# A change to a kernel

A Trainium2 kernel in raw Bass. Each change is traced through the code before it is run; then its result is given, and at the end why.

## The inputs

From the reference program:

~~~python
kernel_name = 'mk_macaron_d1_jaxref_r8_4e8ae1'
~~~

The reference program's inputs, by name, type and shape:

~~~text
L0_attn_x: float32 [4, 512, 128]
L0_attn_in_proj_w: float32 [512, 128]
L0_attn_conv_w: float32 [256, 1, 4]
L0_attn_conv_b: float32 [256]
L0_attn_x_proj_w: float32 [40, 256]
L0_attn_dt_proj_w: float32 [256, 8]
L0_attn_dt_proj_b: float32 [256]
L0_attn_A_log: float32 [256, 16]
L0_attn_D: float32 [256]
L0_attn_out_proj_w: float32 [128, 256]
L0_ffn_gate_w: float32 [8, 128]
L0_ffn_w1: float32 [8, 512, 128]
L0_ffn_w2: float32 [8, 128, 512]
L0_ffn_w3: float32 [8, 512, 128]
~~~

## The kernel

This version passes the check below. Parts that the changes do not touch are left out, as marked.

~~~python
from contextlib import ExitStack
import concourse.bass as bass
from concourse import mybir
B, L, H = 4, 512, 128
TILES = L // 128
F, E = 512, 8
FC = F // 128
DI, DS, DC, DR = 256, 16, 4, 8
DH = DI // 128
LN_EPS = 1e-5
JITTER = 2 * 0.01
BC_ROWS = 96
RING_A = 4
STATE_POSITIONS = 2.25
RING_H = 5
def schedule():
    between = {}
    def put(at, *steps):
        between.setdefault(int(at), []).extend(steps)
    for b in range(1, B):
        put(0, ("norm", "in", b), ("turn", "in", b))
    put(1, ("gate", "in", 0))
    for b in range(B):
        put(3 + b, ("gate_turn", "in", b))
    def mixer(b, at, free):
        put(at, ("post", 1, b), ("norm", "mid", b))
        put(at + 2, ("turn", "mid", b))
        at = max(at + 3, free - 3)
        put(at, ("in_proj", b, 0))
        put(at + 1, ("in_proj", b, 1), ("conv", b))
        at = max(at + 2, free + 1)
        put(at, ("in_proj", b, 2))
        put(at + 1, ("in_proj", b, 3))
        put(at + 2, ("x_dbl", b))
        put(at + 3, ("dt_proj", b, 0))
        put(at + 4, ("dt_proj", b, 1), ("softplus", b))
        at += 6
        put(at, ("decays", b, 0))
        put(at + 1, ("drive", b, 0))
        at += 1
        for s in range(DS):
            x = at + s * STATE_POSITIONS
            if s % 2 == 0 and s + 2 < DS:
                put(x + 1, ("decays", b, s // 2 + 1))
            put(x, ("scan", b, s, 0))
            put(x + STATE_POSITIONS / 3, ("scan", b, s, 1))
            if s + 1 < DS:
                put(x + 2 * STATE_POSITIONS / 3, ("drive", b, s + 1))
            put(x + 2 * STATE_POSITIONS / 3, ("read", b, s))
        at = int(at + DS * STATE_POSITIONS) + 1
        put(at, ("out_proj", b), ("norm", "out", b))
        put(at + 2, ("turn", "out", b))
        put(at + 3, ("gate", "out", b))
        put(at + 6, ("gate_turn", "out", b))
        return at, at + 7
    steps, jobs = [("norm", "in", 0), ("turn", "in", 0)], []
    left = {1: [(1, b, e) for b in range(B) for e in range(E)],
            2: [(2, b, e) for b in range(B) for e in range(E)]}
    at, free, ready = 0, 0, {}
    owed = []
    def pay(n):
        for _ in range(min(n, len(owed))):
            steps.append(owed.pop(0))
    while left[1] or left[2]:
        k = len(jobs)
        can = left[2] and ready.get(left[2][0][1], 10 ** 9) <= at
        if can and (not left[1] or jobs[-1][0] == 1):
            job = left[2].pop(0)
        elif left[1]:
            job = left[1].pop(0)
        else:
            pay(FC + 1)
            for p in sorted(p for p in between if p <= at):
                steps += between.pop(p)
            at += 1
            continue
        jobs.append(job)
        for f in range(FC):
            if job[:2] == (1, 0) and f == 0:
                steps.append(("split", job[2]))
            steps.append(("up", k, f))
            pay(2 if f == 0 else 1)
            for p in sorted(p for p in between if p <= at):
                steps += between.pop(p)
            at += 1
        owed += [("spread", k)] + [("down", k, f) for f in range(FC)]
        if job[2] == E - 1:
            if job[0] == 1:
                free, ready[job[1]] = mixer(job[1], at + FC, free)
            else:
                put(at + FC, ("post", 2, job[1]))
    pay(FC + 1)
    for p in sorted(between):
        steps += between[p]
    return steps, jobs
def macaron_kernel(nc: bass.Bass, x, w13, w2, gate, in_proj, vecs, a_log, x_proj, dt_proj, out_proj,
                   ident, pick, rank, out):
    fp32, fp32r, bf16 = mybir.dt.float32, mybir.dt.float32r, mybir.dt.bfloat16
    ALU, ACT, AX = mybir.AluOpType, mybir.ActivationFunctionType, mybir.AxisListType
    STEPS, JOBS = schedule()
    SCRATCH_STAGES = ("turn", "gate", "gate_turn", "spread", "post", "in_proj", "x_dbl", "dt_proj",
                      "out_proj")
    USE, NORM, GATE, HALVED = {}, {}, {}, {}
# ... lines 104 to 112 left out
    LAST_JOB = {(ffn, b): k for k, (ffn, b, e) in enumerate(JOBS)}
    ADDS = [sum(1 for j in JOBS[:k + 1] if j[2]) for k in range(len(JOBS))]
    POSTS = [s for s in STEPS if s[0] == "post"]
    ctx = ExitStack()
    with ctx:
        def sb(name, shape, dt=fp32):
            return ctx.enter_context(nc.sbuf_tensor(name, shape, dt))
        def bank(name, shape=(128, 512), dt=fp32):
            return ctx.enter_context(nc.psum_tensor(name, list(shape), dt))
        def sem(name):
            return ctx.enter_context(nc.semaphore(name))
# ... lines 124 to 130 left out
        vec = sb("vec", [128, DH, DC + 3])
# ... lines 132 to 150 left out
        wt = sb("wt", [3 * E, B, L], bf16)
        spread = sb("spread", [128, 2, L])
        scaled = sb("scaled", [128, 2, L])
        ysum = sb("ysum", [128, 2, L])
        GT = B * TILES
# ... lines 156 to 168 left out
        silu_z = sb("silu_z", [128, DH, L])
        dt = sb("dt", [128, DH, L])
        dtu = sb("dtu", [128, DH, L])
        y = sb("y", [128, DH, L])
        drive = sb("drive", [128, DH, L])
        state = sb("state", [128, DH, L])
        prod = sb("prod", [128, 2, DH, L])
        decay = sb("decay", [128, RING_A, DH * L])
        bc = sb("bc", [BC_ROWS, L], bf16)
        staged = decay
        dt_x, sp_exp, sp_one, sp_ln = drive, state, prod[:, 0], prod[:, 1]
        sp_diff, sp_den = dt, y
        bc_rest = prod[0:BC_ROWS, 0, 0, :]
        dt_low = prod[0:DR, 0, 1, :]
        bc_mid = prod[:, 1, 0, :].bitcast(bf16)[0:BC_ROWS, 0:L]
        ps_a = [bank(f"ps_a{i}") for i in range(2)]
        ps_b = [bank(f"ps_b{i}") for i in range(2)]
        ps_down = bank("ps_down")
        ps_B = bank("ps_B")
        ps_C = bank("ps_C")
        scratch = bank("scratch")
        scratch_bf = scratch[:, :].bitcast(bf16)
        x_in = [sem(f"x_in{b}") for b in range(B)]
        consts_in = sem("consts_in")
# ... lines 193 to 203 left out
        scratch_ready = sem("scratch_ready")
        scratch_read = sem("scratch_read")
        x_hi_done = sem("x_hi_done")
        gate_gap = sem("gate_gap")
        gate_exp = sem("gate_exp")
        gate_done = sem("gate_done")
        up_done = sem("up_done")
        act_done = sem("act_done")
        h_done = sem("h_done")
        down_done = sem("down_done")
        scaled_done = sem("scaled_done")
        added = sem("added")
        conv_done = sem("conv_done")
        u_done = sem("u_done")
        dt_low_done = sem("dt_low_done")
        bc_hi_done = sem("bc_hi_done")
        bc_done = sem("bc_done")
        sp_abs_done = sem("sp_abs_done")
        sp_exp_done = sem("sp_exp_done")
        sp_one_done = sem("sp_one_done")
        sp_ln_done = sem("sp_ln_done")
        dt_done = sem("dt_done")
        mamba_set = sem("mamba_set")
        decay_done = sem("decay_done")
        B_done = sem("B_done")
# ... lines 229 to 231 left out
        prod_done = sem("prod_done")
        y_added = sem("y_added")
        gated = sem("gated")
        dve_chain = sem("dve_chain")
        pool_chain = sem("pool_chain")
        N_CONSTS = 10
        block = ctx.enter_context(nc.Block())
        def rows(name, b):
            return res[:, b * TILES:(b + 1) * TILES, :]
        def tile(ap, j):
            return ap[:, j * 128:(j + 1) * 128]
        @block.sync
        def _(sp):
            xv = x.rearrange("(t p) h -> p t h", p=128)
            ov = out.rearrange("(t p) h -> p t h", p=128)
            def load_w13(e):
                if e >= RING_A:
                    sp.wait_ge(w_lo_done, e - RING_A + 1)
                sp.dma_start(staged[:, e % RING_A, :], w13[:, e, :]).then_inc(w13_in[e % RING_A], 16)
            sp.dma_start(rows(res, 0), xv[:, 0:TILES, :]).then_inc(x_in[0], 16)
            load_w13(0)
            sp.dma_start(eye[:, :], ident).then_inc(consts_in, 16)
            sp.dma_start(gate_sb[:, :], gate).then_inc(consts_in, 16)
            sp.dma_start(pick_sb[:, :], pick).then_inc(consts_in, 16)
            sp.dma_start(rank_sb[:, :], rank).then_inc(consts_in, 16)
            load_w13(1)
            sp.dma_start(w2_sb[:, 0], w2[:, 0]).then_inc(w2_in[0], 16)
            load_w13(2)
            load_w13(3)
            for e in range(1, E):
                sp.dma_start(w2_sb[:, e], w2[:, e]).then_inc(w2_in[e], 16)
                if e + 3 < E:
                    load_w13(e + 3)
            for b in range(B):
                sp.wait_ge(scratch_read, USE["post", 2, b] + 1)
                sp.dma_start(ov[:, b * TILES:(b + 1) * TILES, :], rows(res, b)).then_inc(out_done, 16)
            sp.wait_ge(out_done, 16 * B)
        @block.gpsimd
        def _(pool):
            nc.gpsimd.memset(mhalf[:, :], -0.5).then_inc(pool_chain, 1)
            pool.wait_ge(pool_chain, 1)
            chain = [1]
            def norm(kind, b):
                n = NORM["norm", kind, b]
                pool.wait_ge(norm_stats, n + 1)
                nc.gpsimd.tensor_scalar(rstd[:, :], mv[:, :, 1], LN_EPS, None, ALU.add).then_inc(pool_chain, 1)
                chain[0] += 1
                pool.wait_ge(pool_chain, chain[0])
                nc.gpsimd.tensor_tensor(rstd[:, :], rstd[:, :], mhalf[:, :], ALU.pow).then_inc(norm_rstd, 1)
            def down(k, f):
                ffn, b, e = JOBS[k]
                if f < FC - 1 or e == 0:
                    return
                n = ADDS[k]
                pool.wait_ge(scaled_done, k + 1)
                if n > 1:
                    pool.wait_ge(added, n - 1)
                nc.gpsimd.tensor_tensor(ysum[:, ffn - 1, :], ysum[:, ffn - 1, :], scaled[:, n % 2, :],
                                        ALU.add).then_inc(added, 1)
            def read(b, s):
                n = b * DS + s
                pool.wait_ge(prod_done, n + 1)
                if n:
                    pool.wait_ge(y_added, n)
                nc.gpsimd.tensor_tensor(y[:, :, :], y[:, :, :], prod[:, n % 2], ALU.add).then_inc(y_added, 1)
            stages = {"norm": norm, "down": down, "read": read}
            for stage, *which in STEPS:
                if stage in stages:
                    stages[stage](*which)
        @block.scalar
        def _(sc):
            xv = x.rearrange("(t p) h -> p t h", p=128)
            for b in range(1, B):
                sc.dma_start(rows(res, b), xv[:, b * TILES:(b + 1) * TILES, :]).then_inc(x_in[b], 16)
            for dst, src in ((vec, vecs), (a_neg, a_log), (in_w, in_proj), (x_w, x_proj), (dt_w, dt_proj),
                             (out_w, out_proj)):
                at = (slice(None),) * len(dst.shape)
                sc.dma_start(dst[at], src).then_inc(consts_in, 16)
            def split(e):
                sc.wait_ge(w13_in[e % RING_A], 16 * (e // RING_A + 1))
                nc.scalar.activation(w13_hi[:, e, :], staged[:, e % RING_A, :], ACT.Copy).then_inc(w_hi_done, 1)
                if e == 1:
                    sc.wait_ge(consts_in, 16 * (N_CONSTS))
                    nc.scalar.activation(a_neg[:, :, :], a_neg[:, :, :], ACT.Exp).then_inc(a_exp, 1)
            def turn(kind, b):
                n = USE["turn", kind, b]
                sc.wait_ge(scratch_ready, n + 1)
                if kind == "mid":
                    nc.scalar.activation(xm[:, :], scratch[:, :], ACT.Copy).then_inc(scratch_read, 1)
                else:
                    nc.scalar.activation(x_hi[:, b, :], scratch[:, :], ACT.Copy).then_inc(x_hi_done, 1)
            def gate(kind, b):
                n = GATE["gate", kind, b]
                t = GT if kind == "in" else TILES
                sc.wait_ge(gate_gap, n + 1)
                nc.scalar.activation(expo[:, :, 0:t, :], gap[:, :, 0:t, :], ACT.Exp, scale=-1.0).then_inc(gate_exp, 1)
            def gate_turn(kind, b):
                sc.wait_ge(scratch_ready, USE["gate_turn", kind, b] + 1)
                nc.scalar.activation(wt[:, b, :], scratch_bf[0:3 * E, 0:L], ACT.Copy).then_inc(scratch_read, 1)
            def up(k, f):
                g = k * FC + f
                sc.wait_ge(up_done, g + 1)
                if g >= 2:
                    sc.wait_ge(h_done, g - 1)
                nc.scalar.activation(act[:, g % 2, :], ps_a[g % 2][:, :], ACT.Silu).then_inc(act_done, 1)
            def spread_(k):
                sc.wait_ge(scratch_ready, USE["spread", k] + 1)
                if k >= 2:
                    sc.wait_ge(scaled_done, k - 1)
                nc.scalar.activation(spread[:, k % 2, :], scratch[:, :], ACT.Copy).then_inc(scratch_read, 1)
            def in_proj_(b, i):
                sc.wait_ge(scratch_ready, USE["in_proj", b, i] + 1)
                if i < DH:
                    if b:
                        sc.wait_ge(conv_done, DH * b)
                    nc.scalar.activation(xs[:, i, DC - 1:], scratch[:, :], ACT.Copy).then_inc(scratch_read, 1)
                else:
                    if b:
                        sc.wait_ge(gated, b)
                    nc.scalar.activation(silu_z[:, i - DH, :], scratch[:, :], ACT.Silu).then_inc(scratch_read, 1)
            def conv_(b):
                for i in range(DH):
                    sc.wait_ge(conv_done, DH * b + i + 1)
                    nc.scalar.activation(u[:, i, :], u[:, i, :], ACT.Silu,
                                         bias=vec[:, i, DC:DC + 1]).then_inc(u_done, 1)
            def x_dbl(b):
                sc.wait_ge(scratch_ready, USE["x_dbl", b] + 1)
                if b:
                    sc.wait_ge(y_added, DS * b)
                nc.scalar.activation(dt_low[:, :], scratch[BC_ROWS:BC_ROWS + DR, :], ACT.Copy).then_inc(dt_low_done, 1)
                if b:
                    sc.wait_ge(B_done, DS * b)
                    sc.wait_ge(C_done, DS * b)
                nc.scalar.activation(bc[:, :], scratch[0:BC_ROWS, :], ACT.Copy).then_inc(bc_hi_done, 1)
            def softplus(b):
                sc.wait_ge(sp_abs_done, b + 1)
                nc.scalar.activation(sp_exp[:, :, :], sp_exp[:, :, :], ACT.Exp).then_inc(sp_exp_done, 1)
                sc.wait_ge(sp_one_done, b + 1)
                nc.scalar.activation(sp_ln, sp_one, ACT.Ln).then_inc(sp_ln_done, 1)
            def decays(b, w):
                sc.wait_ge(dt_done, b + 1)
                if b == 0 and w == 0:
                    sc.wait_ge(w_lo_done, E)
                    sc.wait_ge(a_neg_done, 1)
                for s in (2 * w, 2 * w + 1):
                    n = b * DS + s
                    if n >= RING_A:
                        sc.wait_ge(scan_done, DH * (n - RING_A + 1))
                    for i in range(DH):
                        nc.scalar.activation(decay[:, n % RING_A, i * L:(i + 1) * L], dt[:, i, :], ACT.Exp,
                                             scale=a_neg[:, i, s:s + 1]).then_inc(decay_done, 1)
            stages = {"split": split, "turn": turn, "gate": gate, "gate_turn": gate_turn, "up": up,
                      "spread": spread_, "in_proj": in_proj_, "conv": conv_, "x_dbl": x_dbl,
# ... lines 385 to 389 left out
        def _(pe):
            pe.wait_ge(consts_cast, 1)
            def begin(*step):
                n = USE[step]
                if n:
                    pe.wait_ge(scratch_read, n)
                return n
            def turn(kind, b):
                begin("turn", kind, b)
                pe.wait_ge(norm_done, NORM["norm", kind, b] + 1)
                rows_ = xm[:, :].rearrange("p (t h) -> p t h", h=H) if kind == "mid" else normed
                for j in range(TILES):
                    last = nc.tensor.transpose(tile(scratch, j), rows_[:, j, :], eye[:, :])
                last.then_inc(scratch_ready, 1)
            def gate_(kind, b):
                begin("gate", kind, b)
                batches = range(B) if kind == "in" else (b,)
                for m, bb in enumerate(batches):
                    for j in range(TILES):
                        c = (m * TILES + j) * E
                        for n, (xx, gg) in enumerate(((x_hi, gate_hi), (x_hi, gate_lo), (x_lo, gate_hi))):
                            last = nc.tensor.matmul(scratch[:, c:c + E], tile(xx[:, bb, :], j), gg[:, :],
                                                    start=(n == 0), stop=(n == 2))
                last.then_inc(scratch_ready, 1)
            def gate_turn(kind, b):
                begin("gate_turn", kind, b)
                pe.wait_ge(gate_done, (GATE["gate", kind, 0 if kind == "in" else b]) + 1)
                t = b * TILES if kind == "in" else 0
                for j in range(TILES):
                    last = nc.tensor.transpose(tile(scratch_bf[0:3 * E, :], j),
                                               wparts[:, t + j, :, :].rearrange("p c e -> p (c e)"), eye_bf[:, :])
                last.then_inc(scratch_ready, 1)
            def up(k, f):
                ffn, b, e = JOBS[k]
                g = k * FC + f
                if (ffn, b) == (1, 0) and f == 0:
                    pe.wait_ge(w_lo_done, e + 1)
                if e == 0 and f == 0:
                    pe.wait_ge(scratch_read, USE["turn", "in" if ffn == 1 else "out", b] + 1)
                if g >= 2:
                    pe.wait_ge(h_done, g - 1)
                for bank_, at in ((ps_a[g % 2], f * 128), (ps_b[g % 2], F + f * 128)):
                    hi, lo = w13_hi[:, e, at:at + 128], w13_lo[:, e, at:at + 128]
                    nc.tensor.matmul(bank_[:, :], hi, x_hi[:, b, :], start=True, stop=False)
                    nc.tensor.matmul(bank_[:, :], hi, x_lo[:, b, :], start=False, stop=False)
                    last = nc.tensor.matmul(bank_[:, :], lo, x_hi[:, b, :], start=False, stop=True)
                last.then_inc(up_done, 1)
            def spread_(k):
                ffn, b, e = JOBS[k]
                begin("spread", k)
                nc.tensor.matmul(scratch[:, :], pick_bf[0:3 * E, 32 + e:33 + e].broadcast_to([3 * E, 128]),
                                 wt[:, b, :], start=True, stop=True).then_inc(scratch_ready, 1)
            def down(k, f):
                ffn, b, e = JOBS[k]
                g = k * FC + f
                if f == 0:
                    if (ffn, b) == (1, 0):
                        pe.wait_ge(w2_in[e], 16)
                    if k:
                        pe.wait_ge(scaled_done, k)
                pe.wait_ge(h_done, g + 1)
                nc.tensor.matmul(ps_down[:, :], w2_sb[:, e, f, :], h[:, g % RING_H, :],
                                 start=(f == 0), stop=(f == FC - 1)).then_inc(down_done, 1)
            def post(ffn, b):
                begin("post", ffn, b)
                pe.wait_ge(added, ADDS[LAST_JOB[ffn, b]])
                for j in range(TILES):
                    last = nc.tensor.transpose(tile(scratch, j), tile(ysum[:, ffn - 1, :], j), eye[:, :])
                last.then_inc(scratch_ready, 1)
            def in_proj_(b, i):
                begin("in_proj", b, i)
                if b == 0 and i == 0:
                    pe.wait_ge(consts_in, 16 * (N_CONSTS))
                nc.tensor.matmul(scratch[:, :], tile(in_w, i), xm[:, :], start=True, stop=True).then_inc(scratch_ready, 1)
            def x_dbl(b):
                begin("x_dbl", b)
                pe.wait_ge(u_done, DH * (b + 1))
                for i in range(DH):
                    last = nc.tensor.matmul(scratch[0:BC_ROWS + DR, :], x_w[:, i, :], u[:, i, :],
                                            start=(i == 0), stop=(i == DH - 1))
                last.then_inc(scratch_ready, 1)
            def dt_proj_(b, i):
                begin("dt_proj", b, i)
                pe.wait_ge(dt_low_done, b + 1)
                nc.tensor.matmul(scratch[:, :], tile(dt_w, i), dt_low[:, :], start=True, stop=True)\
                    .then_inc(scratch_ready, 1)
            def drive_(b, s):
                n = b * DS + s
                pe.wait_ge(bc_done, b + 1)
                if n:
                    pe.wait_ge(drive_done, n)
                nc.tensor.matmul(ps_B[:, :], pick_bf[0:BC_ROWS, s:s + 1].broadcast_to([BC_ROWS, 128]), bc[:, :],
                                 start=True, stop=True).then_inc(B_done, 1)
            def read(b, s):
                n = b * DS + s
                if n:
                    pe.wait_ge(prod_done, n)
                nc.tensor.matmul(ps_C[:, :], pick_bf[0:BC_ROWS, DS + s:DS + s + 1].broadcast_to([BC_ROWS, 128]),
                                 bc[:, :], start=True, stop=True).then_inc(C_done, 1)
            def out_proj_(b):
                begin("out_proj", b)
                pe.wait_ge(gated, b + 1)
                for j in range(TILES):
                    for i in range(DH):
                        last = nc.tensor.matmul(tile(scratch, j), tile(y[:, i, :], j), out_w[:, i, :],
                                                start=(i == 0), stop=(i == DH - 1))
                last.then_inc(scratch_ready, 1)
# ... lines 497 to 503 left out
        def _(dve):
            chain = [0]
            def then(instruction):
                chain[0] += 1
                instruction.then_inc(dve_chain, 1)
                dve.wait_ge(dve_chain, chain[0])
            TT, TS, STT = nc.vector.tensor_tensor, nc.vector.tensor_scalar, nc.vector.scalar_tensor_tensor
# ... lines 511 to 514 left out
            then(nc.vector.tensor_copy(gate_hi[:, :], gate_sb[:, :]))
            TT(gate_lo[:, :], gate_sb[:, :], gate_hi[:, :].bitcast(fp32), ALU.subtract).then_inc(consts_cast, 1)
            def split(e):
                dve.wait_ge(w_hi_done, e + 1)
                TT(w13_lo[:, e, :], staged[:, e % RING_A, :], w13_hi[:, e, :].bitcast(fp32),
                   ALU.subtract).then_inc(w_lo_done, 1)
                if e == 1:
                    dve.wait_ge(a_exp, 1)
                    TS(a_neg[:, :, :], a_neg[:, :, :], -1.0, None, ALU.mult).then_inc(a_neg_done, 1)
            def norm(kind, b):
                n = NORM["norm", kind, b]
                xx = rows(res, b)
                if kind == "in":
                    dve.wait_ge(x_in[b], 16)
                else:
                    dve.wait_ge(scratch_read, USE[("post", 1, b) if kind == "mid" else ("out_proj", b)] + 1)
                for j in range(TILES):
                    last = nc.vector.bn_stats(stats[:, j, :], xx[:, j, :])
# ... lines 533 to 537 left out
                if kind == "mid":
                    dst = xm[:, :].rearrange("p (t h) -> p t h", h=H)
                    if b:
                        dve.wait_ge(scratch_ready, USE["in_proj", b - 1, 2 * DH - 1] + 1)
                else:
                    dst = normed
                    others = [s[1:] for s in STEPS if s[0] == "norm" and s[1] != "mid"]
                    at = others.index((kind, b))
                    if at:
                        dve.wait_ge(scratch_ready, USE[("turn",) + tuple(others[at - 1])] + 1)
                for j in range(TILES):
                    last = TS(dst[:, j, :], xx[:, j, :], mv[:, j, 0:1], rstd[:, j:j + 1], ALU.subtract, ALU.mult)
                last.then_inc(norm_done, 1)
            def turn(kind, b):
                if kind == "mid":
                    return
                dve.wait_ge(x_hi_done, HALVED["turn", kind, b] + 1)
                TT(x_lo[:, b, :], scratch[:, :], x_hi[:, b, :].bitcast(fp32), ALU.subtract).then_inc(scratch_read, 1)
            def gate_(kind, b):
                n = GATE["gate", kind, b]
                use = USE["gate", kind, b]
                t = GT if kind == "in" else TILES
                def each(ap):
                    return ap.unsqueeze(2).broadcast_to([128, t, E])
                sco, siz, tmp, fst = score[:, 0:t, :], keep[:, 1, 0:t, :], gtmp[:, 0:t, :], first[:, 0:t]
                rnk = rank_sb[:, :].unsqueeze(1).broadcast_to([128, t, E])
                dve.wait_ge(scratch_ready, use + 1)
                nc.vector.tensor_copy(sco.rearrange("p t e -> p (t e)"), scratch[:, 0:t * E]).then_inc(scratch_read, 1)
                dve.wait_ge(scratch_read, use + 1)
                STT(siz, sco, -1.0, sco, ALU.mult, ALU.max)
                for i in range(2):
# ... lines 569 to 600 left out
                if n:
                    former = [s for s in STEPS if s[0] == "gate_turn"]
                    former = former[former.index(("gate_turn", kind, b)) - 1]
                    dve.wait_ge(scratch_ready, USE[former] + 1)
                then(TT(w, hot[:, 0, 0:t, :], hot[:, 1, 0:t, :], ALU.add))
                then(nc.vector.tensor_copy(wparts[:, 0:t, 0, :], w))
                then(TT(tmp, w, wparts[:, 0:t, 0, :], ALU.subtract))
                then(nc.vector.tensor_copy(wparts[:, 0:t, 1, :], tmp))
                TT(wparts[:, 0:t, 2, :], tmp, wparts[:, 0:t, 1, :], ALU.subtract).then_inc(gate_done, 1)
            def up(k, f):
                g = k * FC + f
                dve.wait_ge(act_done, g + 1)
                if g >= RING_H:
                    dve.wait_ge(down_done, g - RING_H + 1)
                TT(h[:, g % RING_H, :], act[:, g % 2, :], ps_b[g % 2][:, :], ALU.mult).then_inc(h_done, 1)
            def down(k, f):
                ffn, b, e = JOBS[k]
                if f < FC - 1:
                    return
                dve.wait_ge(down_done, (k + 1) * FC)
                dve.wait_ge(scratch_read, USE["spread", k] + 1)
                if e == 0:
                    dst = ysum[:, ffn - 1, :]
                    if b:
                        dve.wait_ge(scratch_ready, USE["post", ffn, b - 1] + 1)
                else:
                    n = ADDS[k]
                    dst = scaled[:, n % 2, :]
                    if n > 2:
                        dve.wait_ge(added, n - 2)
                TT(dst, ps_down[:, :], spread[:, k % 2, :], ALU.mult).then_inc(scaled_done, 1)
            def post(ffn, b):
                dve.wait_ge(scratch_ready, USE["post", ffn, b] + 1)
                xx = rows(res, b).rearrange("p t h -> p (t h)")
                STT(xx, scratch[:, :], 0.5, xx, ALU.mult, ALU.add).then_inc(scratch_read, 1)
            def conv_(b):
                if b:
                    dve.wait_ge(mamba_set, b)
                dve.wait_ge(scratch_read, USE["in_proj", b, DH - 1] + 1)
                for c in range(DC):
                    for i in range(DH):
                        src, tap = xs[:, i, c:c + L], vec[:, i, c:c + 1]
                        if c == 0:
                            last = TS(u[:, i, :], src, tap, None, ALU.mult)
                        else:
                            last = STT(u[:, i, :], src, tap, u[:, i, :], ALU.mult, ALU.add)
                        if c == DC - 1:
                            last.then_inc(conv_done, 1)
                    if c < DC - 1:
                        then(last)
            def x_dbl(b):
                dve.wait_ge(bc_hi_done, b + 1)
                use = USE["x_dbl", b]
                if b:
                    dve.wait_ge(y_added, DS * b)
                TT(bc_rest[:, :], scratch[0:BC_ROWS, :], bc[:, :], ALU.subtract).then_inc(scratch_read, 1)
                dve.wait_ge(scratch_read, use + 1)
                then(nc.vector.tensor_copy(bc_mid[:, :], bc_rest[:, :]))
                nc.vector.tensor_copy(bc[32:64, :], bc_mid[32:64, :])
                TT(bc[64:96, :], bc_rest[64:96, :], bc_mid[64:96, :], ALU.subtract).then_inc(bc_done, 1)
            def dt_proj_(b, i):
                dve.wait_ge(scratch_ready, USE["dt_proj", b, i] + 1)
                TS(dt_x[:, i, :], scratch[:, :], vec[:, i, DC + 1:DC + 2], None, ALU.add).then_inc(scratch_read, 1)
            def softplus(b):
                dve.wait_ge(scratch_read, USE["dt_proj", b, DH - 1] + 1)
                if b:
                    dve.wait_ge(y_added, DS * b)
                    dve.wait_ge(decay_done, DH * DS * b)
                STT(sp_exp[:, :, :], dt_x[:, :, :], -1.0, dt_x[:, :, :], ALU.mult, ALU.min).then_inc(sp_abs_done, 1)
                dve.wait_ge(sp_exp_done, b + 1)
                TS(sp_one, sp_exp[:, :, :], 1.0, None, ALU.add).then_inc(sp_one_done, 1)
                dve.wait_ge(sp_one_done, b + 1)
                dve.wait_ge(u_done, DH * (b + 1))
                then(TS(sp_diff[:, :, :], sp_one, 1.0, None, ALU.subtract))
                then(STT(sp_den[:, :, :], sp_diff[:, :, :], 0.0, sp_diff[:, :, :], ALU.is_equal, ALU.add))
                nc.vector.reciprocal(sp_den[:, :, :], sp_den[:, :, :])
                dve.wait_ge(sp_ln_done, b + 1)
                then(STT(sp_ln, sp_diff[:, :, :], 0.0, sp_ln, ALU.is_equal, ALU.add))
                then(TT(sp_ln, sp_ln, sp_exp[:, :, :], ALU.mult))
                then(TT(sp_ln, sp_ln, sp_den[:, :, :], ALU.mult))
                STT(dt[:, :, :], dt_x[:, :, :], 0.0, sp_ln, ALU.max, ALU.add).then_inc(dt_done, 1)
                for i in range(DH):
                    TS(y[:, i, :], u[:, i, :], vec[:, i, DC + 2:DC + 3], None, ALU.mult)
                dve.wait_ge(dt_done, b + 1)
                TT(dtu[:, :, :], dt[:, :, :], u[:, :, :], ALU.mult).then_inc(mamba_set, 1)
            def drive_(b, s):
                n = b * DS + s
                dve.wait_ge(B_done, n + 1)
                if s == 0:
                    dve.wait_ge(mamba_set, b + 1)
                else:
                    dve.wait_ge(scan_done, DH * n)
                TT(drive[:, :, :], dtu[:, :, :], ps_B[:, :].unsqueeze(1).broadcast_to([128, DH, L]),
                   ALU.mult).then_inc(drive_done, 1)
            def scan(b, s, i):
                n = b * DS + s
                dve.wait_ge(decay_done, DH * n + i + 1)
                dve.wait_ge(drive_done, n + 1)
                if n:
                    dve.wait_ge(prod_done, n)
                nc.vector.tensor_tensor_scan(state[:, i, :], decay[:, n % RING_A, i * L:(i + 1) * L], drive[:, i, :],
                                             0.0, ALU.mult, ALU.add).then_inc(scan_done, 1)
            def read(b, s):
                n = b * DS + s
                dve.wait_ge(C_done, n + 1)
                dve.wait_ge(scan_done, DH * (n + 1))
                if n >= 2:
                    dve.wait_ge(y_added, n - 1)
                TT(prod[:, n % 2], state[:, :, :], ps_C[:, :].unsqueeze(1).broadcast_to([128, DH, L]),
                   ALU.mult).then_inc(prod_done, 1)
            def out_proj_(b):
                dve.wait_ge(y_added, DS * (b + 1))
                TT(y[:, :, :], y[:, :, :], silu_z[:, :, :], ALU.mult).then_inc(gated, 1)
                dve.wait_ge(scratch_ready, USE["out_proj", b] + 1)
                xx = rows(res, b).rearrange("p t h -> p (t h)")
                TT(xx, scratch[:, :], xx, ALU.add).then_inc(scratch_read, 1)
            stages = {"split": split, "norm": norm, "turn": turn, "gate": gate_, "up": up, "down": down,
                      "post": post, "conv": conv_, "x_dbl": x_dbl, "dt_proj": dt_proj_, "softplus": softplus,
                      "drive": drive_, "scan": scan, "read": read, "out_proj": out_proj_}
            for stage, *which in STEPS:
                if stage in stages:
                    stages[stage](*which)
def kernel(L0_attn_x, L0_attn_in_proj_w, L0_attn_conv_w, L0_attn_conv_b, L0_attn_x_proj_w, L0_attn_dt_proj_w,
           L0_attn_dt_proj_b, L0_attn_A_log, L0_attn_D, L0_attn_out_proj_w, L0_ffn_gate_w, L0_ffn_w1,
           L0_ffn_w2, L0_ffn_w3):
# ... lines 726 to 728 left out
    def halves(a):
        a = np.asarray(a)
        return a.reshape(DH, 128, -1).transpose(1, 0, 2)
# ... lines 732 to 738 left out
    arrays = {
# ... lines 740 to 752 left out
        "rank": np.tile(np.arange(E, 0, -1, dtype=np.float32), (128, 1)),
# ... lines 754 to 756 left out
    args = [nc.dram_tensor(name, a.shape, mybir.dt.from_np(a.dtype), kind="ExternalInput").ap()
            for name, a in arrays.items()]
    out = nc.dram_tensor("out", (B * L, H), mybir.dt.float32, kind="ExternalOutput").ap()
# ... lines 760 to 763 left out
~~~

## The check

Each version is built for the chip and then run in the instruction-level simulator with its race detector on. The run must end, and the outputs must be finite and agree with the reference within bounds. A version can fail by a data race, a semaphore race, a deadlock, NaN or inf, wrong values, a read of memory that it has not written, or a refusal by the build. The simulator fills memory that was never written with NaN and refuses most reads of bytes that still belong to an earlier tile.

## Change 1, to the kernel above

~~~diff
--- before.py
+++ after.py
@@ -12,20 +12,22 @@
 BC_ROWS = 96
 RING_A = 4
 STATE_POSITIONS = 2.25
+POOL_CHUNKS = (1, 3)
 RING_H = 5
 def schedule():
     between = {}
     def put(at, *steps):
         between.setdefault(int(at), []).extend(steps)
     for b in range(1, B):
-        put(0, ("norm", "in", b), ("turn", "in", b))
-    put(1, ("gate", "in", 0))
+        put(b - 1, ("norm", "in", b))
+        put(b, ("turn", "in", b))
+    put(4, ("gate", "in", 0))
     for b in range(B):
-        put(3 + b, ("gate_turn", "in", b))
+        put(6 + b // 2, ("gate_turn", "in", b))
     def mixer(b, at, free):
         put(at, ("post", 1, b), ("norm", "mid", b))
         put(at + 2, ("turn", "mid", b))
-        at = max(at + 3, free - 3)
+        at = max(at + 3, free - 1)
         put(at, ("in_proj", b, 0))
         put(at + 1, ("in_proj", b, 1), ("conv", b))
         at = max(at + 2, free + 1)
@@ -53,7 +55,7 @@
         put(at + 3, ("gate", "out", b))
         put(at + 6, ("gate_turn", "out", b))
         return at, at + 7
-    steps, jobs = [("norm", "in", 0), ("turn", "in", 0)], []
+    steps, jobs = [("norm", "in", 0), ("split", 0), ("turn", "in", 0)], []
     left = {1: [(1, b, e) for b in range(B) for e in range(E)],
             2: [(2, b, e) for b in range(B) for e in range(E)]}
     at, free, ready = 0, 0, {}
@@ -76,8 +78,8 @@
             continue
         jobs.append(job)
         for f in range(FC):
-            if job[:2] == (1, 0) and f == 0:
-                steps.append(("split", job[2]))
+            if job[:2] == (1, 0) and f == 0 and job[2] + 1 < E:
+                steps.append(("split", job[2] + 1))
             steps.append(("up", k, f))
             pay(2 if f == 0 else 1)
             for p in sorted(p for p in between if p <= at):
@@ -178,6 +180,7 @@
         staged = decay
         dt_x, sp_exp, sp_one, sp_ln = drive, state, prod[:, 0], prod[:, 1]
         sp_diff, sp_den = dt, y
+        tanh_u = state
         bc_rest = prod[0:BC_ROWS, 0, 0, :]
         dt_low = prod[0:DR, 0, 1, :]
         bc_mid = prod[:, 1, 0, :].bitcast(bf16)[0:BC_ROWS, 0:L]
@@ -209,12 +212,17 @@
         gate_done = sem("gate_done")
         up_done = sem("up_done")
         act_done = sem("act_done")
-        h_done = sem("h_done")
+        b_copied = sem("b_copied")
+        q_done = sem("q_done")
+        h_dve_done = sem("h_dve_done")
+        h_pool_done = sem("h_pool_done")
         down_done = sem("down_done")
         scaled_done = sem("scaled_done")
         added = sem("added")
         conv_done = sem("conv_done")
+        tanh_u_done = sem("tanh_u_done")
         u_done = sem("u_done")
+        tanh_z = sem("tanh_z")
         dt_low_done = sem("dt_low_done")
         bc_hi_done = sem("bc_hi_done")
         bc_done = sem("bc_done")
@@ -240,6 +248,13 @@
             return res[:, b * TILES:(b + 1) * TILES, :]
         def tile(ap, j):
             return ap[:, j * 128:(j + 1) * 128]
+        def pool_chunks(n):
+            return sum(1 for g in range(n % FC) if g in POOL_CHUNKS) + n // FC * len(POOL_CHUNKS)
+        def h_is_done(engine, g):
+            if g % FC in POOL_CHUNKS:
+                engine.wait_ge(h_pool_done, pool_chunks(g + 1))
+            else:
+                engine.wait_ge(h_dve_done, g + 1 - pool_chunks(g + 1))
         @block.sync
         def _(sp):
             xv = x.rearrange("(t p) h -> p t h", p=128)
@@ -278,6 +293,14 @@
                 chain[0] += 1
                 pool.wait_ge(pool_chain, chain[0])
                 nc.gpsimd.tensor_tensor(rstd[:, :], rstd[:, :], mhalf[:, :], ALU.pow).then_inc(norm_rstd, 1)
+            def up(k, f):
+                if f not in POOL_CHUNKS:
+                    return
+                g = k * FC + f
+                pool.wait_ge(b_copied, pool_chunks(g + 1))
+                pool.wait_ge(q_done, g + 1)
+                nc.gpsimd.tensor_tensor(h[:, g % RING_H, :], h[:, g % RING_H, :], act[:, g % 2, :],
+                                        ALU.mult).then_inc(h_pool_done, 1)
             def down(k, f):
                 ffn, b, e = JOBS[k]
                 if f < FC - 1 or e == 0:
@@ -294,7 +317,7 @@
                 if n:
                     pool.wait_ge(y_added, n)
                 nc.gpsimd.tensor_tensor(y[:, :, :], y[:, :, :], prod[:, n % 2], ALU.add).then_inc(y_added, 1)
-            stages = {"norm": norm, "down": down, "read": read}
+            stages = {"norm": norm, "up": up, "down": down, "read": read}
             for stage, *which in STEPS:
                 if stage in stages:
                     stages[stage](*which)
@@ -332,8 +355,12 @@
                 g = k * FC + f
                 sc.wait_ge(up_done, g + 1)
                 if g >= 2:
-                    sc.wait_ge(h_done, g - 1)
-                nc.scalar.activation(act[:, g % 2, :], ps_a[g % 2][:, :], ACT.Silu).then_inc(act_done, 1)
+                    h_is_done(sc, g - 2)
+                nc.scalar.activation(act[:, g % 2, :], ps_a[g % 2][:, :], ACT.Tanh, scale=0.5).then_inc(act_done, 1)
+                if f in POOL_CHUNKS:
+                    if g >= RING_H:
+                        sc.wait_ge(down_done, g - RING_H + 1)
+                    nc.scalar.activation(h[:, g % RING_H, :], ps_b[g % 2][:, :], ACT.Copy).then_inc(b_copied, 1)
             def spread_(k):
                 sc.wait_ge(scratch_ready, USE["spread", k] + 1)
                 if k >= 2:
@@ -348,21 +375,22 @@
                 else:
                     if b:
                         sc.wait_ge(gated, b)
-                    nc.scalar.activation(silu_z[:, i - DH, :], scratch[:, :], ACT.Silu).then_inc(scratch_read, 1)
+                    nc.scalar.activation(silu_z[:, i - DH, :], scratch[:, :], ACT.Tanh, scale=0.5).then_inc(tanh_z, 1)
             def conv_(b):
+                if b:
+                    sc.wait_ge(prod_done, DS * b)
                 for i in range(DH):
                     sc.wait_ge(conv_done, DH * b + i + 1)
-                    nc.scalar.activation(u[:, i, :], u[:, i, :], ACT.Silu,
-                                         bias=vec[:, i, DC:DC + 1]).then_inc(u_done, 1)
+                    nc.scalar.activation(tanh_u[:, i, :], u[:, i, :], ACT.Tanh, scale=0.5).then_inc(tanh_u_done, 1)
             def x_dbl(b):
                 sc.wait_ge(scratch_ready, USE["x_dbl", b] + 1)
                 if b:
                     sc.wait_ge(y_added, DS * b)
-                nc.scalar.activation(dt_low[:, :], scratch[BC_ROWS:BC_ROWS + DR, :], ACT.Copy).then_inc(dt_low_done, 1)
+                nc.scalar.activation(dt_low[:, :], scratch[BC_ROWS:BC_ROWS + DR, :], ACT.Copy, scale=0.5).then_inc(dt_low_done, 1)
                 if b:
                     sc.wait_ge(B_done, DS * b)
                     sc.wait_ge(C_done, DS * b)
-                nc.scalar.activation(bc[:, :], scratch[0:BC_ROWS, :], ACT.Copy).then_inc(bc_hi_done, 1)
+                nc.scalar.activation(bc[:, :], scratch[0:BC_ROWS, :], ACT.Copy, scale=0.5).then_inc(bc_hi_done, 1)
             def softplus(b):
                 sc.wait_ge(sp_abs_done, b + 1)
                 nc.scalar.activation(sp_exp[:, :, :], sp_exp[:, :, :], ACT.Exp).then_inc(sp_exp_done, 1)
@@ -427,7 +455,11 @@
                 if e == 0 and f == 0:
                     pe.wait_ge(scratch_read, USE["turn", "in" if ffn == 1 else "out", b] + 1)
                 if g >= 2:
-                    pe.wait_ge(h_done, g - 1)
+                    if f in POOL_CHUNKS:
+                        pe.wait_ge(q_done, g - 1)
+                        pe.wait_ge(b_copied, pool_chunks(g - 1))
+                    else:
+                        h_is_done(pe, g - 2)
                 for bank_, at in ((ps_a[g % 2], f * 128), (ps_b[g % 2], F + f * 128)):
                     hi, lo = w13_hi[:, e, at:at + 128], w13_lo[:, e, at:at + 128]
                     nc.tensor.matmul(bank_[:, :], hi, x_hi[:, b, :], start=True, stop=False)
@@ -447,7 +479,7 @@
                         pe.wait_ge(w2_in[e], 16)
                     if k:
                         pe.wait_ge(scaled_done, k)
-                pe.wait_ge(h_done, g + 1)
+                h_is_done(pe, g)
                 nc.tensor.matmul(ps_down[:, :], w2_sb[:, e, f, :], h[:, g % RING_H, :],
                                  start=(f == 0), stop=(f == FC - 1)).then_inc(down_done, 1)
             def post(ffn, b):
@@ -610,9 +642,13 @@
             def up(k, f):
                 g = k * FC + f
                 dve.wait_ge(act_done, g + 1)
+                STT(act[:, g % 2, :], act[:, g % 2, :], 1.0, ps_a[g % 2][:, :], ALU.add, ALU.mult).then_inc(q_done, 1)
+                if f in POOL_CHUNKS:
+                    return
                 if g >= RING_H:
                     dve.wait_ge(down_done, g - RING_H + 1)
-                TT(h[:, g % RING_H, :], act[:, g % 2, :], ps_b[g % 2][:, :], ALU.mult).then_inc(h_done, 1)
+                dve.wait_ge(q_done, g + 1)
+                TT(h[:, g % RING_H, :], act[:, g % 2, :], ps_b[g % 2][:, :], ALU.mult).then_inc(h_dve_done, 1)
             def down(k, f):
                 ffn, b, e = JOBS[k]
                 if f < FC - 1:
@@ -632,7 +668,7 @@
             def post(ffn, b):
                 dve.wait_ge(scratch_ready, USE["post", ffn, b] + 1)
                 xx = rows(res, b).rearrange("p t h -> p (t h)")
-                STT(xx, scratch[:, :], 0.5, xx, ALU.mult, ALU.add).then_inc(scratch_read, 1)
+                STT(xx, scratch[:, :], 0.25, xx, ALU.mult, ALU.add).then_inc(scratch_read, 1)
             def conv_(b):
                 if b:
                     dve.wait_ge(mamba_set, b)
@@ -641,19 +677,27 @@
                     for i in range(DH):
                         src, tap = xs[:, i, c:c + L], vec[:, i, c:c + 1]
                         if c == 0:
-                            last = TS(u[:, i, :], src, tap, None, ALU.mult)
+                            last = TS(u[:, i, :], src, tap, vec[:, i, DC:DC + 1], ALU.mult, ALU.add)
                         else:
                             last = STT(u[:, i, :], src, tap, u[:, i, :], ALU.mult, ALU.add)
                         if c == DC - 1:
                             last.then_inc(conv_done, 1)
                     if c < DC - 1:
                         then(last)
+                for i in range(DH):
+                    dve.wait_ge(tanh_u_done, DH * b + i + 1)
+                    STT(u[:, i, :], tanh_u[:, i, :], 1.0, u[:, i, :], ALU.add, ALU.mult).then_inc(u_done, 1)
+            def in_proj_(b, i):
+                if i >= DH:
+                    dve.wait_ge(tanh_z, DH * b + i - DH + 1)
+                    STT(silu_z[:, i - DH, :], silu_z[:, i - DH, :], 1.0, scratch[:, :], ALU.add,
+                        ALU.mult).then_inc(scratch_read, 1)
             def x_dbl(b):
                 dve.wait_ge(bc_hi_done, b + 1)
                 use = USE["x_dbl", b]
                 if b:
                     dve.wait_ge(y_added, DS * b)
-                TT(bc_rest[:, :], scratch[0:BC_ROWS, :], bc[:, :], ALU.subtract).then_inc(scratch_read, 1)
+                STT(bc_rest[:, :], scratch[0:BC_ROWS, :], 0.5, bc[:, :], ALU.mult, ALU.subtract).then_inc(scratch_read, 1)
                 dve.wait_ge(scratch_read, use + 1)
                 then(nc.vector.tensor_copy(bc_mid[:, :], bc_rest[:, :]))
                 nc.vector.tensor_copy(bc[32:64, :], bc_mid[32:64, :])
@@ -680,9 +724,9 @@
                 then(TT(sp_ln, sp_ln, sp_den[:, :, :], ALU.mult))
                 STT(dt[:, :, :], dt_x[:, :, :], 0.0, sp_ln, ALU.max, ALU.add).then_inc(dt_done, 1)
                 for i in range(DH):
-                    TS(y[:, i, :], u[:, i, :], vec[:, i, DC + 2:DC + 3], None, ALU.mult)
+                    TS(y[:, i, :], u[:, i, :], vec[:, i, DC + 2:DC + 3], 0.5, ALU.mult, ALU.mult)
                 dve.wait_ge(dt_done, b + 1)
-                TT(dtu[:, :, :], dt[:, :, :], u[:, :, :], ALU.mult).then_inc(mamba_set, 1)
+                STT(dtu[:, :, :], dt[:, :, :], 0.5, u[:, :, :], ALU.mult, ALU.mult).then_inc(mamba_set, 1)
             def drive_(b, s):
                 n = b * DS + s
                 dve.wait_ge(B_done, n + 1)
@@ -710,13 +754,13 @@
                    ALU.mult).then_inc(prod_done, 1)
             def out_proj_(b):
                 dve.wait_ge(y_added, DS * (b + 1))
-                TT(y[:, :, :], y[:, :, :], silu_z[:, :, :], ALU.mult).then_inc(gated, 1)
+                STT(y[:, :, :], y[:, :, :], 0.5, silu_z[:, :, :], ALU.mult, ALU.mult).then_inc(gated, 1)
                 dve.wait_ge(scratch_ready, USE["out_proj", b] + 1)
                 xx = rows(res, b).rearrange("p t h -> p (t h)")
                 TT(xx, scratch[:, :], xx, ALU.add).then_inc(scratch_read, 1)
             stages = {"split": split, "norm": norm, "turn": turn, "gate": gate_, "up": up, "down": down,
-                      "post": post, "conv": conv_, "x_dbl": x_dbl, "dt_proj": dt_proj_, "softplus": softplus,
-                      "drive": drive_, "scan": scan, "read": read, "out_proj": out_proj_}
+                      "post": post, "in_proj": in_proj_, "conv": conv_, "x_dbl": x_dbl, "dt_proj": dt_proj_,
+                      "softplus": softplus, "drive": drive_, "scan": scan, "read": read, "out_proj": out_proj_}
             for stage, *which in STEPS:
                 if stage in stages:
                     stages[stage](*which)
~~~

### Trace

1. Hunks, in order.
 - `schedule`: adds `POOL_CHUNKS=(1,3)`. The input norms, turns, `gate` and `gate_turn` get new positions; `free - 3` becomes `free - 1`. `split 0` moves to the start and the other splits one job earlier.
 - Aliases and semaphores: `tanh_u = state`. `h_done` is replaced by `b_copied`, `q_done`, `h_dve_done` and `h_pool_done`, and `tanh_u_done` and `tanh_z` are added.
 - Helpers: `pool_chunks` and `h_is_done`.
 - Pool: new `up`, touching `h` and `act`.
 - Scalar: Tanh in `up`, `in_proj_` and `conv_`; a copy of `ps_b` into `h`; scale 0.5 in `x_dbl`.
 - PE: new waits in `up` and `down`.
 - Vector: q in `act`, 0.25 in `post`, bias in the first conv tap, new `in_proj_`, and factors 0.5 in `x_dbl`, `softplus` and `out_proj_`.

2. Positions of the first steps. The list starts with norm in 0, split 0, turn in 0. `at` is 0. Each trip of the job loop appends `up`, then calls `pay`, then emits every `between` entry with p <= at, then increments `at`.
 - k=0, f=0, at=0: split 1, up(0,0), nothing owed, then norm in 1.
 - f=1, at=1: up(0,1), turn in 1, norm in 2.
 - f=2, at=2: up(0,2), turn in 2, norm in 3.
 - f=3, at=3: up(0,3), turn in 3.
 - After the f loop, `owed += [("spread", k)] + ...` holds spread 0 and the four downs of job 0.
 - k=1, f=0, at=4: split 2, up(1,0), then `pay(2 if f == 0 else 1)` emits spread 0 and down(0,0). Only then does `gate in 0` (position 4) come out.
 - at=6: gate_turn in 0 and in 1. at=7: gate_turn in 2 and in 3.

3. Does spread 0 need anything from gate_turn in 0? PE `spread_` does `begin("spread", k)` and then a matmul with moving operand `wt[:, b, :]`, here `wt[:, 0, :]`. The only printed writer of `wt` is scalar `gate_turn`: `nc.scalar.activation(wt[:, b, :], scratch_bf[0:3 * E, 0:L], ACT.Copy)`. `begin` waits `scratch_read` for earlier scratch uses only. Before the change `put(1, gate)` and `put(3 + b, gate_turn)` placed gate_turn in 0 at position 3, after up(0,3) and before job 1, so that scratch wait covered the write. Now gate_turn in 0 comes at position 6, after spread 0.

4. Could PE reach gate_turn first by some other route? PE issues its stages in STEPS order. The scratch count for spread 0 is its index among scratch uses, which does not include gate_turn. The scalar engine also reaches `spread_` for k=0 before its `gate_turn`. So the matmul reads `wt` rows 0 to 23, batch 0, before anything printed has written them. Spread 1 is paid at k=2, f=0, at=8, after all four gate_turns, so only job 0 is hit. `wt` is declared with `sb` and has no printed memset. Lines 104 to 112, which build USE, and some setup lines are left out, but `USE` is indexed by steps and STEPS comes straight from `schedule()`.

5. Is this also a race or a deadlock? The later write follows PE's gate_turn transpose and its `scratch_ready`, and PE issued spread 0 before that. Scalar's write is therefore ordered behind the read, so this is not an unordered pair. Spread 0 waits only for the turns' `scratch_read`, and scratch uses follow one sequence. PE reaches spread 0 without blocking.

6. Semaphore arithmetic for `h`. `pool_chunks(2)` = 1, `pool_chunks(4)` = 2. g=0 gives h_dve 1, g=2 gives 3-1 = 2, g=1 gives h_pool 1, g=3 gives 2, g=5 gives `pool_chunks(6)` = 3. All match the increments.
 - PE at g=3 waits `q_done` 2 and `b_copied` `pool_chunks(2)` = 1: chunk 1's readers of ps_a and ps_b are finished.
 - PE at g=4 waits `h_is_done(2)`: the vector product has read ps_b, and the q before it has read ps_a.
 - `act` slot g%2: scalar waits `h_is_done(g-2)` before overwriting it.

7. `h` ring. Scalar at g=7 waits `down_done` 3, which is down(0,2). That is paid at at=6, before up(1,3). At g=5 it waits 1, down(0,0), paid after up(1,0). The waits point backward in STEPS, so no cycle. Pool waits both `b_copied` and `q_done` before reading, and PE waits `h_is_done` before down.

8. `tanh_u` on `state`. Could conv(b) be stuck before read(b-1,15)? For a start at0, the last read is put at int(at0+35.25) = at0+35, and free = at0+37. conv(b) is at least (free-1)+1 = at0+37, behind it, so `prod_done >= DS*b` is reachable. Softplus writes `sp_exp` on vector after vector has read `tanh_u`. Closed.

9. Does the new vector `in_proj_` have its result visible in `out_proj_`? It increments `scratch_read`, and softplus waits the later dt_proj count. The read of `scratch` after scalar's read is ordered by `tanh_z`, values 2b+1 and 2b+2. The bank is not read by both at once, which the Trainium skill's PSUM page forbids.

10. Scaling. q is (tanh(a/2)+1)a = 2 silu(a), undone by 0.25. u is doubled and undone by 0.5 in dt_low, bc, the D term and dtu. z is doubled and undone by 0.5 in `out_proj_`. STT in `x_dbl` gives 0.5*scratch - bc, which matches. Each new vector operand pair has at most one PSUM tensor, and Pool has only SBUF operands. The dtype of `h` is left out.

11. Splits: split e+1 comes a job before its up. The staged ring still waits `w_lo_done`, and decays wait `w_lo_done, E`. Closed.

12. Weighing. The chunk split and tanh rewrite hold on the printed lines. The new gate positions put spread 0 ahead of gate_turn in 0 on every schedule, so its matmul should read never-written `wt`. Since that memory is filled with NaN, the same event could be reported as NaN in `scratch`, `spread` and `ysum`. The unwritten read is met first, and that is the forecast.

Verdict before the run: it reads memory that it has not written, or goes out of bounds (chance of passing: 4 in 100).

### Result

The version read memory that it had not written, or went out of bounds.

~~~text
RuntimeError: Attempt to read data for sbuf tensor wt (id: 33) accessed memory that's uninitialized
~~~

## Trying a fix

Steps 2 to 4 found this fault. The uninitialized tensor `wt` is the moving operand of PE `spread_` for job 0, paid at position 4, while change 1 puts `("gate", "in", 0)` at 4 and `("gate_turn", "in", 0)` at 6. Batch 0 must be turned by position 3.

~~~diff
--- before.py
+++ after.py
@@ -22,7 +22,7 @@
         put(b - 1, ("norm", "in", b))
         put(b, ("turn", "in", b))
-    put(4, ("gate", "in", 0))
+    put(3, ("gate", "in", 0))
     for b in range(B):
-        put(6 + b // 2, ("gate_turn", "in", b))
+        put(6 + b // 2 if b else 3, ("gate_turn", "in", b))
     def mixer(b, at, free):
         put(at, ("post", 1, b), ("norm", "mid", b))
~~~

Position 3 now yields turn in 3, gate in 0 and gate_turn in 0 before job 1 starts, so `scratch_read` covers the write of `wt[:, 0, :]` before spread 0. The other batches are turned at 6 and 7, long before their first spread. `USE` should follow the list. No wait points forward, so a deadlock is unlikely; the main risk is a race or value error in the chunk split or tanh code that the early stop hid. Chance of passing: 85 in 100.

The patched version passed the check.

The run confirms that producing batch 0 of `wt` before spread 0 removes the unwritten read, and that no fault behind it stops the check; the patched version was not run on a chip. The patch cures the fault. It gives up the later places of the gate and of gate_turn 0, which now share position 3 with turn in 3. Another place to mend may be `owed`, by paying spread 0 later. No run tested either of the patch's two changed lines alone.

## Why change 1 failed

The deciding rule comes from the code and the checker: PE and scalar both walk STEPS in order, `pay` runs before the `between` entries of the same trip, and a matmul's read of bytes never written is refused. `begin` orders a spread only behind earlier scratch uses. Before the change, gate_turn 0 was one of those uses, and its scalar copy raised the awaited count. A chip would be harmed too (not run): job 0 would be weighted by leftover bytes.

The trace in hindsight. The cause named is the real one. Steps 2 and 3 decided it, and their positions recount correctly.

The counts in steps 6 to 8 recompute correctly: `pool_chunks(6)` is 3, `down_done` 3 is down(0,2), and the last read falls at at0+35 against conv at at0+37.

Steps 3 and 4 also rest on the loops in which PE and scalar walk STEPS, which are among the left-out lines; only the loops of Pool and vector are printed. Step 4 leans on the left-out USE lines and setup lines; the message confirms that something in the part of `wt` that was read had not been written by then. The pass of the patched version, which keeps the Tanh and Pool chunk code, settles the doubts of steps 6 to 11 for the simulator only.

To carry over. When a change moves a producer step or a consumer step in a generated schedule, expand the first trips by hand, including which of `pay` and `between` emits first. Check that the producer precedes the first consumer wherever only a shared in-order count orders them.
